# A change to a kernel

A Trainium2 kernel in Tile for eight cores. Each change is traced through the code before it is run; then its result is given, and at the end why.

## The inputs

From the reference program:

~~~python
kernel_name = 'mk_adaln_ffn_d1_seqx_r4_c4f3bc'
~~~

The reference program's inputs, by name, type and shape, before any split over the cores:

~~~text
x: bfloat16 [8, 256, 512]
cond_2048: bfloat16 [8, 512]
L0_cond_W_ih: bfloat16 [512, 1536]
L0_cond_W_hh: bfloat16 [512, 1536]
L0_cond_b_ih: bfloat16 [1536]
L0_cond_b_hh: bfloat16 [1536]
L0_ffn_w_gate: bfloat16 [512, 8]
L0_ffn_w_gate_up: bfloat16 [8, 512, 512]
L0_ffn_w_down: bfloat16 [8, 256, 512]
L0_ffn_w_sh_gate_up: bfloat16 [512, 2048]
L0_ffn_w_sh_down: bfloat16 [1024, 512]
~~~

## The kernel

This version passes the check below.

~~~python
from concourse import mybir
from concourse.masks import make_identity
from concourse.replica_groups import get_cc_xor_peer_info
A = mybir.AluOpType
F = mybir.ActivationFunctionType
BF = mybir.dt.bfloat16
F16 = mybir.dt.float16
F32 = mybir.dt.float32
SWEEPS = 7
GROUP = [list(range(8))]
def input_shard_spec():
    batch = ("core_a", "core_b", "hbm")
    return {"x": (batch, None, None), "cond_2048": (batch, None)}
def kernel(tc, ins, outs):
    nc = tc.nc
    out = outs[0]
    with tc.sbuf_pool(name="sb", bufs=1) as sb, tc.sbuf_pool(name="wk", bufs=2) as wk, tc.psum_pool(name="ps", bufs=1) as ps:
        def T(shape, dt, name):
            return sb.tile(shape, dt, name=name)
        def P(i, shape, name, dt=F32):
            return ps.tile(shape, dt, name=name, tag=f"b{i}")
        xn = T([128, 2, 512], BF, "xn")
        nc.sync.dma_start(out=xn[:], in_=ins["x"][0].rearrange("(i p) d -> p i d", p=128))
        bias2 = T([2, 1536], BF, "bias2")
        cn = T([4, 128], BF, "cn")
        nc.scalar.dma_start(out=cn[:], in_=ins["cond_2048"][0].rearrange("(k p) -> k p", p=128))
        nc.scalar.dma_start(out=bias2[0:1, :], in_=ins["L0_cond_b_hh"][None, :])
        nc.scalar.dma_start(out=bias2[1:2, :], in_=ins["L0_cond_b_ih"][None, :])
        wih = [[T([128, 2, 3, 256], BF, f"wih{q}{h}") for h in range(2)] for q in range(2)]
        wih_src = ins["L0_cond_W_ih"].rearrange("(h k p) (g q c) -> q h p k g c", h=2, p=128, g=3, q=2)
        for q in range(2):
            for h in range(2):
                for k in range(2):
                    nc.sync.dma_start(out=wih[q][h][:, k], in_=wih_src[q, h, :, k])
        whh = [T([128, 1536], BF, f"whh{k}") for k in range(4)]
        for k in range(4):
            nc.sync.dma_start(out=whh[k][:], in_=ins["L0_cond_W_hh"][k * 128:(k + 1) * 128, :])
        wg = T([128, 4, 8], BF, "wg")
        nc.sync.dma_start(out=wg[:], in_=ins["L0_ffn_w_gate"].rearrange("(k p) e -> p k e", p=128))
        wsg = T([128, 4, 2048], BF, "wsg")
        nc.sync.dma_start(out=wsg[:], in_=ins["L0_ffn_w_sh_gate_up"].rearrange("(k p) f -> p k f", p=128))
        wgu = [T([128, 4, 512], BF, f"wgu{e}") for e in range(8)]
        for e in range(8):
            nc.sync.dma_start(out=wgu[e][:], in_=ins["L0_ffn_w_gate_up"][e].rearrange("(k p) f -> p k f", p=128))
        wsd = T([128, 8, 512], BF, "wsd")
        nc.sync.dma_start(out=wsd[:], in_=ins["L0_ffn_w_sh_down"].rearrange("(i p) d -> p i d", p=128))
        wd = T([128, 16, 512], BF, "wd")
        nc.sync.dma_start(out=wd[:], in_=ins["L0_ffn_w_down"].rearrange("e (i p) d -> p (e i) d", p=128))
        ident = T([128, 128], BF, "ident")
        make_identity(nc, ident[:])
        ones2 = T([2, 256], BF, "ones2")
        nc.vector.memset(ones2[:], 1.0)
        sel_i = T([2, 256], BF, "sel_i")
        nc.vector.memset(sel_i[:], 1.0)
        nc.vector.memset(sel_i[0:1, :], 0.0)
        dl = [[T([128, 260], BF, f"dl{j}_{v}") for v in range(3)] for j in range(4)]
        for j in range(4):
            for v in range(2):
                nc.gpsimd.memset(dl[j][v][:, 1:2], 0.0)
        hf = [[T([128, 256], F16, f"hf{j}_{v}") for v in range(2)] for j in range(4)]
        hS = [T([128, 260], F16, f"hS{j}") for j in range(4)]
        hT = [t[:, 2:258] for t in hS]
        iota8 = T([128, 8], F32, "iota8")
        nc.gpsimd.iota(iota8[:], pattern=[[1, 8]], base=0, channel_multiplier=0, allow_small_or_imprecise_dtypes=True)
        warm = T([128, 512], BF, "warm")
        nc.vector.memset(warm[:], 1.0)
        wp = P(0, [128, 512], "wp")
        for i in range(8):
            nc.tensor.matmul(wp[:], lhsT=warm[:, 0:128], rhs=warm[:], start=True, stop=True, skip_group_check=True)
        tr = [P(6 + i, [128, 4, 128], f"tr{i}", BF) for i in range(2)]
        xT = T([128, 4, 256], BF, "xT")
        for i in range(2):
            for k in range(4):
                nc.tensor.transpose(tr[i][:, k, :], xn[:, i, k * 128:(k + 1) * 128], ident[:])
            nc.vector.tensor_copy(out=xT[:, :, i * 128:(i + 1) * 128], in_=tr[i][:])
        trc = P(5, [128, 4], "trc", BF)
        nc.tensor.transpose(trc[:], cn[:], ident[0:4, 0:4])
        h0 = T([128, 4], F32, "h0")
        nc.vector.tensor_copy(out=h0[:], in_=trc[:])
        for j in range(4):
            nc.vector.tensor_copy(out=dl[j][2][:, 1:2], in_=h0[:, j:j + 1])
            nc.vector.tensor_copy(out=hS[j][:, 1:2], in_=h0[:, j:j + 1])
        ga = [P(2 * j, [128, 2, 256], f"ga{j}") for j in range(4)]
        gb = [P(2 * j + 1, [128, 2, 256], f"gb{j}") for j in range(4)]
        def mm(o, w, r, start=False):
            nc.tensor.matmul(o, lhsT=w, rhs=r, start=start, stop=True, skip_group_check=True)
        def col(g, j):
            return slice(g * 512 + j * 128, g * 512 + (j + 1) * 128)
        def x_gates(pa, pb, j):
            q, c = j // 2, (j % 2) * 128
            for k in range(4):
                w = wih[q][k // 2]
                mm(pa[:, 0, :], w[:, k % 2, 0, c:c + 128], xT[:, k, :], start=(k == 0))
                mm(pb[:, 1, :], w[:, k % 2, 2, c:c + 128], xT[:, k, :], start=(k == 0))
                mm(pb[:, 0, :], w[:, k % 2, 1, c:c + 128], xT[:, k, :])
            mm(pa[:, 0, :], bias2[:, col(0, j)], ones2[:])
            mm(pa[:, 1, :], bias2[0:1, col(2, j)], ones2[0:1, :])
            mm(pb[:, 1, :], bias2[:, col(2, j)], sel_i[:])
            mm(pb[:, 0, :], bias2[:, col(1, j)], ones2[:])
        def h_gates(pa, pb, j, k, hk):
            mm(pa[:, 0, :], whh[k][:, col(0, j)], hk)
            mm(pa[:, 1, :], whh[k][:, col(2, j)], hk)
            mm(pb[:, 0, :], whh[k][:, col(1, j)], hk)
        for j in range(4):
            x_gates(ga[j], gb[j], j)
        i_n = [T([128, 256], F16, f"i_n{j}") for j in range(4)]
        def cell(pa, pb, xin, j, h):
            r = wk.tile([128, 256], F16, name="r")
            nc.scalar.activation(out=r[:], in_=pa[:, 0, :], func=F.Sigmoid)
            t1 = wk.tile([128, 256], F16, name="t1")
            nc.vector.tensor_tensor(out=t1[:], in0=r[:], in1=pa[:, 1, :], op=A.mult)
            t2 = wk.tile([128, 256], F16, name="t2")
            nc.vector.tensor_tensor(out=t2[:], in0=t1[:], in1=xin, op=A.add)
            z = wk.tile([128, 256], F16, name="z")
            nc.scalar.activation(out=z[:], in_=pb[:, 0, :], func=F.Sigmoid)
            zc = wk.tile([128, 256], F16, name="zc")
            nc.scalar.activation(out=zc[:], in_=pb[:, 0, :], func=F.Sigmoid, scale=-1.0)
            n = wk.tile([128, 256], F16, name="n")
            nc.scalar.activation(out=n[:], in_=t2[:], func=F.Tanh)
            b = wk.tile([128, 256], F16, name="b")
            nc.vector.tensor_tensor(out=b[:], in0=zc[:], in1=n[:], op=A.mult)
            nc.vector.tensor_tensor_scan(out=h, data0=z[:], data1=b[:], initial=h0[:, j:j + 1], op0=A.mult, op1=A.add)
        def slot(m, j, deltas):
            for k, d in deltas:
                h_gates(ga[j], gb[j], j, k, d[:, 1:257])
            if m == 0:
                nc.scalar.activation(out=i_n[j][:], in_=gb[j][:, 1, :], func=F.Copy)
            h = hT[j] if m == SWEEPS else hf[j][m % 2][:]
            cell(ga[j], gb[j], i_n[j][:], j, h)
            d = dl[j][2] if m == 0 else dl[j][m % 2]
            if m == 0:
                nc.gpsimd.tensor_copy(out=d[:, 2:258], in_=h)
            else:
                nc.gpsimd.tensor_tensor(out=d[:, 2:258], in0=h, in1=hf[j][(m - 1) % 2][:], op=A.subtract)
            return d
        hist = []
        applied = [[-1] * 4 for _ in range(4)]
        for m in range(SWEEPS + 1):
            for j in range(4):
                s = 4 * m + j
                ds = []
                if m > 0:
                    lag = 3 if m < SWEEPS else max(1, j + 1)
                    for s2 in range(max(0, s - 8), s - lag + 1):
                        if s2 > applied[j][s2 % 4]:
                            ds.append((s2 % 4, hist[s2]))
                            applied[j][s2 % 4] = s2
                hist.append(slot(m, j, ds))
        acts = T([128, 24, 256], BF, "acts")
        def gu_w(i, k, half):
            if i < 8:
                return wsg[:, k, half * 1024 + i * 128: half * 1024 + (i + 1) * 128]
            e, ii = divmod(i - 8, 2)
            return wgu[e][:, k, half * 256 + ii * 128: half * 256 + (ii + 1) * 128]
        def pair_mm(p, i, ks):
            for k in ks:
                for half in range(2):
                    mm(p[:, half, :], gu_w(i, k, half), hT[k], start=(k == 0 and half == 0))
        def pair_act(p, i, cb):
            sg = wk.tile([128, 256], BF, name="sg", bufs=4)
            nc.scalar.activation(out=sg[:], in_=p[:, 0, :], func=F.Silu)
            if cb is not None:
                sc = wk.tile([128, 256], BF, name="sc", bufs=4)
                nc.gpsimd.tensor_tensor(out=sc[:], in0=sg[:], in1=cb, op=A.mult)
                sg = sc
            nc.vector.tensor_tensor(out=acts[:, i, :], in0=sg[:], in1=p[:, 1, :], op=A.mult)
        lgs = T([128, 2, 8], F32, "lgs")
        comb = T([128, 2, 8], BF, "comb")
        m8 = T([128, 2, 8], F32, "m8")
        ix = T([128, 2, 8], mybir.dt.uint32, "ix")
        ixf = T([128, 2, 2], F32, "ixf")
        wt = T([128, 2, 2], F32, "wt")
        df = T([128, 2], F32, "df")
        th = T([128, 2], F32, "th")
        e1 = T([128, 2, 8], F32, "e1")
        e2 = T([128, 2, 8], F32, "e2")
        cbs = T([128, 8, 256], BF, "cbs")
        def router():
            lg = P(6, [128, 2, 8], "lg")
            for i in range(2):
                for k in range(4):
                    mm(lg[:, i, :], hT[k][:, i * 128:(i + 1) * 128], wg[:, k, :], start=(i == 0 and k == 0))
            nc.vector.tensor_copy(out=lgs[:], in_=lg[:])
            for i in range(2):
                nc.vector.max(out=m8[:, i, :], in_=lgs[:, i, :])
            for i in range(2):
                nc.vector.max_index(out=ix[:, i, :], in_max=m8[:, i, :], in_values=lgs[:, i, :])
            nc.vector.tensor_tensor(out=df[:], in0=m8[:, :, 0], in1=m8[:, :, 1], op=A.subtract)
            nc.scalar.activation(out=th[:], in_=df[:], func=F.Tanh, scale=0.5)
            nc.vector.tensor_copy(out=ixf[:], in_=ix[:, :, 0:2])
            nc.vector.tensor_scalar(wt[:, :, 0], th[:], 0.5, 0.5, A.mult, A.add)
            nc.vector.tensor_scalar(wt[:, :, 1], th[:], -0.5, 0.5, A.mult, A.add)
            for i in range(2):
                nc.vector.tensor_scalar(e1[:, i, :], iota8[:], ixf[:, i, 0:1], wt[:, i, 0:1], A.is_equal, A.mult)
                nc.vector.tensor_scalar(e2[:, i, :], iota8[:], ixf[:, i, 1:2], wt[:, i, 1:2], A.is_equal, A.mult)
            nc.vector.tensor_tensor(out=comb[:], in0=e1[:], in1=e2[:], op=A.add)
        def ffn_up(extra=None):
            pr = [P(i, [128, 2, 256], f"pp{i}") for i in range(6)]
            for i in range(6):
                pair_mm(pr[i], i, (0, 1, 2))
            router()
            for i in range(6):
                pair_mm(pr[i], i, (3,))
                pair_act(pr[i], i, None)
            for i in range(6, 8):
                p = P(i % 6, [128, 2, 256], "pp")
                pair_mm(p, i, range(4))
                pair_act(p, i, None)
            for q in range(4):
                cp = P(6 + q % 2, [128, 2, 256], "cp")
                for ee in range(2):
                    for i in range(2):
                        mm(cp[:, ee, i * 128:(i + 1) * 128], comb[:, i, 2 * q + ee:2 * q + ee + 1].broadcast_to([128, 128]), ident[:], start=(ee == 0 and i == 0))
                nc.scalar.activation(out=cbs[:, 2 * q:2 * q + 2, :], in_=cp[:], func=F.Copy)
            for i in range(8, 24):
                p = P(i % 6, [128, 2, 256], "pp")
                pair_mm(p, i, range(4))
                pair_act(p, i, cbs[:, (i - 8) // 2, :])
                if i == 11 and extra is not None:
                    extra()
        ones1 = T([128, 1], BF, "ones1")
        nc.vector.memset(ones1[:], 1.0)
        nrm = T([128, 2, 2], F32, "nrm")
        okb = T([128, 2], BF, "okb")
        def squares(deltas):
            return [sq_t(src) for j in range(4) for src in (deltas[j], hT[j])]
        def sq_t(src):
            sq = wk.tile([128, 256], BF, name="sq", bufs=8)
            nc.gpsimd.tensor_tensor(out=sq[:], in0=src, in1=src, op=A.mult)
            return sq
        def unconverged(sqs, flag):
            p = P(7, [128, 2, 2], "nrmp")
            for n, sq in enumerate(sqs):
                for i in range(2):
                    mm(p[:, i, n % 2:n % 2 + 1], sq[:, i * 128:(i + 1) * 128], ones1[:], start=(n == 0 and i == 0))
            nc.vector.tensor_copy(out=nrm[:], in_=p[:])
            nc.vector.scalar_tensor_tensor(out=okb[:], in0=nrm[:, :, 0], scalar=65536.0, in1=nrm[:, :, 1], op0=A.mult, op1=A.is_le)
            cnt = P(7, [1, 1], "cnt")
            for i in range(2):
                mm(cnt[:], okb[:, i:i + 1], ones1[:], start=(i == 0))
            nc.vector.tensor_scalar(flag[:], cnt[:], -1.0, 256.0, A.mult, A.add)
        def sweep(last_h=None):
            for j in range(4):
                pa = P(2 * (j % 2), [128, 2, 256], "fa")
                pb = P(2 * (j % 2) + 1, [128, 2, 256], "fb")
                x_gates(pa, pb, j)
                for k in range(4):
                    h_gates(pa, pb, j, k, hS[k][:, 1:257])
                xin = wk.tile([128, 256], F16, name="xin")
                nc.scalar.activation(out=xin[:], in_=pb[:, 1, :], func=F.Copy)
                h = hT[j]
                if last_h is not None:
                    h = hf[j][0][:]
                cell(pa, pb, xin[:], j, h)
                if last_h is not None:
                    nc.vector.tensor_tensor(out=dl[j][0][:, 2:258], in0=h, in1=hT[j], op=A.subtract)
                    nc.vector.tensor_copy(out=hT[j], in_=h)
        pieces = [(0, 0, 512), (1, 0, 256), (1, 256, 512)]
        def down(n):
            i, a, b = pieces[n]
            o = P(6 + n % 2, [128, b - a], "od")
            for c in range(24):
                mm(o[:], acts[:, c, i * 128:(i + 1) * 128], wsd[:, c, a:b] if c < 8 else wd[:, c - 8, a:b], start=(c == 0))
            nc.vector.tensor_tensor(out=mine[n][:], in0=o[:], in1=xn[:, i, a:b], op=A.add)
        mine = [T([128, b - a], BF, f"mine{n}") for n, (i, a, b) in enumerate(pieces)]
        every = [T([128, 8, b - a], BF, f"every{n}") for n, (i, a, b) in enumerate(pieces)]
        flag = T([1, 1], mybir.dt.int32, "flag")
        flag2 = T([1, 1], mybir.dt.int32, "flag2")
        sqs = squares([hist[4 * SWEEPS + j][:, 2:258] for j in range(4)])
        ffn_up(lambda: unconverged(sqs, flag))
        down(0)
        bad = nc.values_load(flag[0:1, 0:1], min_val=0, max_val=256)
        with tc.If(bad > 0):
            with tc.For_i(0, 5, 1):
                sweep()
            sweep(last_h=True)
            unconverged(squares([dl[j][0][:, 2:258] for j in range(4)]), flag2)
            bad2 = nc.values_load(flag2[0:1, 0:1], min_val=0, max_val=256)
            with tc.If(bad2 > 0):
                with tc.For_i(0, 256, 1):
                    sweep()
            ffn_up()
            down(0)
        arrive = sum(bin(get_cc_xor_peer_info(r, r).peer_dma_mask).count("1") for r in range(1, 8))
        with tc.collective(replica_groups=GROUP, shared_outs=[e[:] for e in every], sems=len(pieces)) as cc:
            for n, (i, a, b) in enumerate(pieces):
                if n:
                    down(n)
                for arm in tc.SwitchCoreId([mybir.EngineType.Pool, mybir.EngineType.SP]):
                    rank = arm.logical % 8
                    if rank:
                        to = get_cc_xor_peer_info(arm.logical, rank, node_id_4=arm.node_id_4)
                        cc.remote_dma(every[n][:, rank, :], mine[n][:], remote_sem=cc.sems[n], pid=to.peer_pid,
                                      routing_id=to.peer_routing_id, dma_engine_mask=to.peer_dma_mask)
                    else:
                        if n == 0:
                            cc.wait_entry_barrier(synchronizes=[e[:] for e in every])
                        rows = slice(i * 128, (i + 1) * 128)
                        nc.sync.dma_start(out=out[0, rows, a:b], in_=mine[n][:])
                        cc.wait_inc(cc.sems[n], arrive, acquire=[every[n][:]])
                        nc.sync.dma_start(out=out[1:8, rows, a:b].rearrange("r p d -> p r d"), in_=every[n][:, 1:8, :])
~~~

## The check

Each version is built for the chip and then run in the instruction-level simulator with its race detector on. The run must end, and the outputs must be finite and agree with the reference within bounds. A version can fail by a data race, a semaphore race, a deadlock, NaN or inf, wrong values, a read of memory that it has not written, or a refusal by the build. The simulator fills memory that was never written with NaN and refuses most reads of bytes that still belong to an earlier tile. Tile gives a tile its slot at its first write; tiles of one tag take their slots in the order in which the code first writes them, while other ready work may be reordered; a deadlock over slots is found when the kernel is built.

## Change 1, to the kernel above

~~~diff
--- before.py
+++ after.py
@@ -6,7 +6,7 @@
 BF = mybir.dt.bfloat16
 F16 = mybir.dt.float16
 F32 = mybir.dt.float32
-SWEEPS = 7
+SWEEPS = 6
 GROUP = [list(range(8))]
 def input_shard_spec():
     batch = ("core_a", "core_b", "hbm")
@@ -48,15 +48,15 @@
         nc.sync.dma_start(out=wd[:], in_=ins["L0_ffn_w_down"].rearrange("e (i p) d -> p (e i) d", p=128))
         ident = T([128, 128], BF, "ident")
         make_identity(nc, ident[:])
-        ones2 = T([2, 256], BF, "ones2")
+        ones2 = T([2, 128], BF, "ones2")
         nc.vector.memset(ones2[:], 1.0)
-        sel_i = T([2, 256], BF, "sel_i")
+        sel_i = T([2, 128], BF, "sel_i")
         nc.vector.memset(sel_i[:], 1.0)
         nc.vector.memset(sel_i[0:1, :], 0.0)
-        dl = [[T([128, 260], BF, f"dl{j}_{v}") for v in range(3)] for j in range(4)]
+        dl = [[[T([128, 132], BF, f"dl{j}_{v}_{w}") for w in range(3)] for v in range(2)] for j in range(4)]
         for j in range(4):
-            for v in range(2):
-                nc.gpsimd.memset(dl[j][v][:, 1:2], 0.0)
+            nc.gpsimd.memset(dl[j][0][0][:, 1:2], 0.0)
+            nc.gpsimd.memset(dl[j][0][1][:, 1:2], 0.0)
         hf = [[T([128, 256], F16, f"hf{j}_{v}") for v in range(2)] for j in range(4)]
         hS = [T([128, 260], F16, f"hS{j}") for j in range(4)]
         hT = [t[:, 2:258] for t in hS]
@@ -78,74 +78,78 @@
         h0 = T([128, 4], F32, "h0")
         nc.vector.tensor_copy(out=h0[:], in_=trc[:])
         for j in range(4):
-            nc.vector.tensor_copy(out=dl[j][2][:, 1:2], in_=h0[:, j:j + 1])
+            nc.vector.tensor_copy(out=dl[j][0][2][:, 1:2], in_=h0[:, j:j + 1])
             nc.vector.tensor_copy(out=hS[j][:, 1:2], in_=h0[:, j:j + 1])
-        ga = [P(2 * j, [128, 2, 256], f"ga{j}") for j in range(4)]
-        gb = [P(2 * j + 1, [128, 2, 256], f"gb{j}") for j in range(4)]
         def mm(o, w, r, start=False):
             nc.tensor.matmul(o, lhsT=w, rhs=r, start=start, stop=True, skip_group_check=True)
         def col(g, j):
             return slice(g * 512 + j * 128, g * 512 + (j + 1) * 128)
-        def x_gates(pa, pb, j):
+        def x_gates(p, j, v):
             q, c = j // 2, (j % 2) * 128
+            xs = slice(v * 128, (v + 1) * 128)
             for k in range(4):
                 w = wih[q][k // 2]
-                mm(pa[:, 0, :], w[:, k % 2, 0, c:c + 128], xT[:, k, :], start=(k == 0))
-                mm(pb[:, 1, :], w[:, k % 2, 2, c:c + 128], xT[:, k, :], start=(k == 0))
-                mm(pb[:, 0, :], w[:, k % 2, 1, c:c + 128], xT[:, k, :])
-            mm(pa[:, 0, :], bias2[:, col(0, j)], ones2[:])
-            mm(pa[:, 1, :], bias2[0:1, col(2, j)], ones2[0:1, :])
-            mm(pb[:, 1, :], bias2[:, col(2, j)], sel_i[:])
-            mm(pb[:, 0, :], bias2[:, col(1, j)], ones2[:])
-        def h_gates(pa, pb, j, k, hk):
-            mm(pa[:, 0, :], whh[k][:, col(0, j)], hk)
-            mm(pa[:, 1, :], whh[k][:, col(2, j)], hk)
-            mm(pb[:, 0, :], whh[k][:, col(1, j)], hk)
+                for g, o in ((0, 0), (1, 1), (2, 3)):
+                    mm(p[:, o, :], w[:, k % 2, g, c:c + 128], xT[:, k, xs], start=(k == 0 and g == 0))
+            mm(p[:, 0, :], bias2[:, col(0, j)], ones2[:])
+            mm(p[:, 1, :], bias2[:, col(1, j)], ones2[:])
+            mm(p[:, 2, :], bias2[0:1, col(2, j)], ones2[0:1, :])
+            mm(p[:, 3, :], bias2[:, col(2, j)], sel_i[:])
+        def h_gates(p, j, k, hk):
+            mm(p[:, 2, :], whh[k][:, col(2, j)], hk)
+            mm(p[:, 0, :], whh[k][:, col(0, j)], hk)
+            mm(p[:, 1, :], whh[k][:, col(1, j)], hk)
+        ga = [[P(2 * j + v, [128, 4, 128], f"ga{j}{v}") for v in range(2)] for j in range(4)]
         for j in range(4):
-            x_gates(ga[j], gb[j], j)
-        i_n = [T([128, 256], F16, f"i_n{j}") for j in range(4)]
-        def cell(pa, pb, xin, j, h):
-            r = wk.tile([128, 256], F16, name="r")
-            nc.scalar.activation(out=r[:], in_=pa[:, 0, :], func=F.Sigmoid)
-            t1 = wk.tile([128, 256], F16, name="t1")
-            nc.vector.tensor_tensor(out=t1[:], in0=r[:], in1=pa[:, 1, :], op=A.mult)
-            t2 = wk.tile([128, 256], F16, name="t2")
-            nc.vector.tensor_tensor(out=t2[:], in0=t1[:], in1=xin, op=A.add)
-            z = wk.tile([128, 256], F16, name="z")
-            nc.scalar.activation(out=z[:], in_=pb[:, 0, :], func=F.Sigmoid)
-            zc = wk.tile([128, 256], F16, name="zc")
-            nc.scalar.activation(out=zc[:], in_=pb[:, 0, :], func=F.Sigmoid, scale=-1.0)
-            n = wk.tile([128, 256], F16, name="n")
+            for v in range(2):
+                x_gates(ga[j][v], j, v)
+        i_n = [[T([128, 128], F16, f"i_n{j}{v}") for v in range(2)] for j in range(4)]
+        def cell(p, xin, h, before, add):
+            rz = wk.tile([128, 2, 128], F16, name="rz", bufs=4)
+            nc.scalar.activation(out=rz[:], in_=p[:, 0:2, :], func=F.Sigmoid)
+            t1 = wk.tile([128, 128], F16, name="t1", bufs=4)
+            nc.vector.tensor_tensor(out=t1[:], in0=rz[:, 0, :], in1=p[:, 2, :], op=A.mult)
+            t2 = wk.tile([128, 128], F16, name="t2", bufs=4)
+            add.tensor_tensor(out=t2[:], in0=t1[:], in1=xin, op=A.add)
+            zc = wk.tile([128, 128], F16, name="zc", bufs=4)
+            nc.scalar.activation(out=zc[:], in_=p[:, 1, :], func=F.Sigmoid, scale=-1.0)
+            n = wk.tile([128, 128], F16, name="n", bufs=4)
             nc.scalar.activation(out=n[:], in_=t2[:], func=F.Tanh)
-            b = wk.tile([128, 256], F16, name="b")
+            b = wk.tile([128, 128], F16, name="b", bufs=4)
             nc.vector.tensor_tensor(out=b[:], in0=zc[:], in1=n[:], op=A.mult)
-            nc.vector.tensor_tensor_scan(out=h, data0=z[:], data1=b[:], initial=h0[:, j:j + 1], op0=A.mult, op1=A.add)
-        def slot(m, j, deltas):
+            nc.vector.tensor_tensor_scan(out=h, data0=rz[:, 1, :], data1=b[:], initial=before, op0=A.mult, op1=A.add)
+        def state(m, j):
+            return hT[j] if m == SWEEPS else hf[j][m % 2][:]
+        def slot(m, j, v, deltas):
+            p = ga[j][v]
             for k, d in deltas:
-                h_gates(ga[j], gb[j], j, k, d[:, 1:257])
+                h_gates(p, j, k, d[:, 1:129])
             if m == 0:
-                nc.scalar.activation(out=i_n[j][:], in_=gb[j][:, 1, :], func=F.Copy)
-            h = hT[j] if m == SWEEPS else hf[j][m % 2][:]
-            cell(ga[j], gb[j], i_n[j][:], j, h)
-            d = dl[j][2] if m == 0 else dl[j][m % 2]
+                nc.scalar.activation(out=i_n[j][v][:], in_=p[:, 3, :], func=F.Copy)
+            h = state(m, j)
+            cell(p, i_n[j][v][:], h[:, v * 128:(v + 1) * 128], h[:, 127:128] if v else h0[:, j:j + 1], ADD[v])
+            d = dl[j][v][2 if m == 0 else m % 2]
+            new = h[:, v * 127:(v + 1) * 128]
             if m == 0:
-                nc.gpsimd.tensor_copy(out=d[:, 2:258], in_=h)
+                nc.gpsimd.tensor_copy(out=d[:, 2 - v:130], in_=new)
             else:
-                nc.gpsimd.tensor_tensor(out=d[:, 2:258], in0=h, in1=hf[j][(m - 1) % 2][:], op=A.subtract)
+                nc.gpsimd.tensor_tensor(out=d[:, 2 - v:130], in0=new, in1=hf[j][(m - 1) % 2][:, v * 127:(v + 1) * 128], op=A.subtract)
             return d
-        hist = []
+        ADD = (nc.vector, nc.gpsimd)
+        hist = [[], []]
         applied = [[-1] * 4 for _ in range(4)]
         for m in range(SWEEPS + 1):
             for j in range(4):
                 s = 4 * m + j
-                ds = []
+                todo = []
                 if m > 0:
-                    lag = 3 if m < SWEEPS else max(1, j + 1)
+                    lag = 1 if m == SWEEPS and j == 0 else 2
                     for s2 in range(max(0, s - 8), s - lag + 1):
                         if s2 > applied[j][s2 % 4]:
-                            ds.append((s2 % 4, hist[s2]))
+                            todo.append(s2)
                             applied[j][s2 % 4] = s2
-                hist.append(slot(m, j, ds))
+                for v in range(2):
+                    hist[v].append(slot(m, j, v, [(s2 % 4, hist[v][s2]) for s2 in todo]))
         acts = T([128, 24, 256], BF, "acts")
         def gu_w(i, k, half):
             if i < 8:
@@ -176,7 +180,7 @@
         e2 = T([128, 2, 8], F32, "e2")
         cbs = T([128, 8, 256], BF, "cbs")
         def router():
-            lg = P(6, [128, 2, 8], "lg")
+            lg = P(7, [128, 2, 8], "lg")
             for i in range(2):
                 for k in range(4):
                     mm(lg[:, i, :], hT[k][:, i * 128:(i + 1) * 128], wg[:, k, :], start=(i == 0 and k == 0))
@@ -194,7 +198,7 @@
                 nc.vector.tensor_scalar(e1[:, i, :], iota8[:], ixf[:, i, 0:1], wt[:, i, 0:1], A.is_equal, A.mult)
                 nc.vector.tensor_scalar(e2[:, i, :], iota8[:], ixf[:, i, 1:2], wt[:, i, 1:2], A.is_equal, A.mult)
             nc.vector.tensor_tensor(out=comb[:], in0=e1[:], in1=e2[:], op=A.add)
-        def ffn_up(extra=None):
+        def ffn_up(banks, extra=None):
             pr = [P(i, [128, 2, 256], f"pp{i}") for i in range(6)]
             for i in range(6):
                 pair_mm(pr[i], i, (0, 1, 2))
@@ -207,7 +211,7 @@
                 pair_mm(p, i, range(4))
                 pair_act(p, i, None)
             for q in range(4):
-                cp = P(6 + q % 2, [128, 2, 256], "cp")
+                cp = P(banks[q % len(banks)], [128, 2, 256], "cp")
                 for ee in range(2):
                     for i in range(2):
                         mm(cp[:, ee, i * 128:(i + 1) * 128], comb[:, i, 2 * q + ee:2 * q + ee + 1].broadcast_to([128, 128]), ident[:], start=(ee == 0 and i == 0))
@@ -223,11 +227,15 @@
         nrm = T([128, 2, 2], F32, "nrm")
         okb = T([128, 2], BF, "okb")
         def squares(deltas):
-            return [sq_t(src) for j in range(4) for src in (deltas[j], hT[j])]
-        def sq_t(src):
-            sq = wk.tile([128, 256], BF, name="sq", bufs=8)
-            nc.gpsimd.tensor_tensor(out=sq[:], in0=src, in1=src, op=A.mult)
-            return sq
+            sqs = []
+            for j in range(4):
+                sq = wk.tile([128, 256], BF, name="sq", bufs=8)
+                for v in range(2):
+                    nc.gpsimd.tensor_tensor(out=sq[:, v * 128:(v + 1) * 128], in0=deltas[j][v], in1=deltas[j][v], op=A.mult)
+                sh = wk.tile([128, 256], BF, name="sh", bufs=8)
+                nc.gpsimd.tensor_tensor(out=sh[:], in0=hT[j], in1=hT[j], op=A.mult)
+                sqs += [sq, sh]
+            return sqs
         def unconverged(sqs, flag):
             p = P(7, [128, 2, 2], "nrmp")
             for n, sq in enumerate(sqs):
@@ -239,53 +247,56 @@
             for i in range(2):
                 mm(cnt[:], okb[:, i:i + 1], ones1[:], start=(i == 0))
             nc.vector.tensor_scalar(flag[:], cnt[:], -1.0, 256.0, A.mult, A.add)
-        def sweep(last_h=None):
+        def sweep(last=False):
             for j in range(4):
-                pa = P(2 * (j % 2), [128, 2, 256], "fa")
-                pb = P(2 * (j % 2) + 1, [128, 2, 256], "fb")
-                x_gates(pa, pb, j)
-                for k in range(4):
-                    h_gates(pa, pb, j, k, hS[k][:, 1:257])
-                xin = wk.tile([128, 256], F16, name="xin")
-                nc.scalar.activation(out=xin[:], in_=pb[:, 1, :], func=F.Copy)
-                h = hT[j]
-                if last_h is not None:
-                    h = hf[j][0][:]
-                cell(pa, pb, xin[:], j, h)
-                if last_h is not None:
-                    nc.vector.tensor_tensor(out=dl[j][0][:, 2:258], in0=h, in1=hT[j], op=A.subtract)
+                for v in range(2):
+                    p = P(v, [128, 4, 128], "fa")
+                    x_gates(p, j, v)
+                    for k in range(4):
+                        h_gates(p, j, k, hS[k][:, 1 + v * 128:129 + v * 128])
+                    xin = wk.tile([128, 128], F16, name="xin")
+                    nc.scalar.activation(out=xin[:], in_=p[:, 3, :], func=F.Copy)
+                    h = hf[j][0][:] if last else hT[j]
+                    half = slice(v * 128, (v + 1) * 128)
+                    cell(p, xin[:], h[:, half], h[:, 127:128] if v else h0[:, j:j + 1], nc.vector)
+                    if last:
+                        nc.vector.tensor_tensor(out=fd[:, j, half], in0=h[:, half], in1=hT[j][:, half], op=A.subtract)
+                if last:
                     nc.vector.tensor_copy(out=hT[j], in_=h)
+        fd = T([128, 4, 256], BF, "fd")
         pieces = [(0, 0, 512), (1, 0, 256), (1, 256, 512)]
-        def down(n):
+        def down(n, o=None):
             i, a, b = pieces[n]
-            o = P(6 + n % 2, [128, b - a], "od")
+            if o is None:
+                o = P(6 + n % 2, [128, b - a], "od")
             for c in range(24):
                 mm(o[:], acts[:, c, i * 128:(i + 1) * 128], wsd[:, c, a:b] if c < 8 else wd[:, c - 8, a:b], start=(c == 0))
-            nc.vector.tensor_tensor(out=mine[n][:], in0=o[:], in1=xn[:, i, a:b], op=A.add)
+            return o
         mine = [T([128, b - a], BF, f"mine{n}") for n, (i, a, b) in enumerate(pieces)]
         every = [T([128, 8, b - a], BF, f"every{n}") for n, (i, a, b) in enumerate(pieces)]
         flag = T([1, 1], mybir.dt.int32, "flag")
         flag2 = T([1, 1], mybir.dt.int32, "flag2")
-        sqs = squares([hist[4 * SWEEPS + j][:, 2:258] for j in range(4)])
-        ffn_up(lambda: unconverged(sqs, flag))
-        down(0)
+        sqs = squares([[hist[v][4 * SWEEPS + j][:, 2:130] for v in range(2)] for j in range(4)])
+        ffn_up((6, 7), lambda: unconverged(sqs, flag))
+        o = down(0)
         bad = nc.values_load(flag[0:1, 0:1], min_val=0, max_val=256)
         with tc.If(bad > 0):
             with tc.For_i(0, 5, 1):
                 sweep()
-            sweep(last_h=True)
-            unconverged(squares([dl[j][0][:, 2:258] for j in range(4)]), flag2)
+            sweep(last=True)
+            unconverged(squares([[fd[:, j, v * 128:(v + 1) * 128] for v in range(2)] for j in range(4)]), flag2)
             bad2 = nc.values_load(flag2[0:1, 0:1], min_val=0, max_val=256)
             with tc.If(bad2 > 0):
                 with tc.For_i(0, 256, 1):
                     sweep()
-            ffn_up()
-            down(0)
+            ffn_up((7,))
+            down(0, o)
         arrive = sum(bin(get_cc_xor_peer_info(r, r).peer_dma_mask).count("1") for r in range(1, 8))
         with tc.collective(replica_groups=GROUP, shared_outs=[e[:] for e in every], sems=len(pieces)) as cc:
             for n, (i, a, b) in enumerate(pieces):
                 if n:
-                    down(n)
+                    o = down(n)
+                nc.vector.tensor_tensor(out=mine[n][:], in0=o[:], in1=xn[:, i, a:b], op=A.add)
                 for arm in tc.SwitchCoreId([mybir.EngineType.Pool, mybir.EngineType.SP]):
                     rank = arm.logical % 8
                     if rank:
~~~

### Trace

1. The diff in order.
 - `SWEEPS` goes from 7 to 6.
 - `ones2` and `sel_i` shrink to [2,128]. `dl` becomes [j][v][w] with 132 columns, and the zero memsets cover only v=0, w=0 and 1. `h0` goes to `dl[j][0][2]`.
 - `x_gates` and `h_gates` pack four gates of 128 tokens into one bank. `ga[j][v]` takes tag b{2j+v}.
 - `cell` uses wk tags rz, t1, t2, zc, n and b with bufs=4. Its scan takes `before`, and its add runs on an engine passed in.
 - `slot` works on halves. `hist` is kept per v, and the lag changes.
 - `router` uses b7, and `ffn_up` takes `banks`.
 - `squares` has tags sq and sh.
 - `sweep` uses b0 and b1, with a new tile `fd`.
 - `down` returns `o` and may reuse one. The residual add moves into the collective loop.

2. Bank layout. [128,4,128] fp32 is 4*128*4 = 2048 bytes, exactly one bank. The only start is `start=(k == 0 and g == 0)`, on columns 0..127. The Trainium skill's PSUM page says a first_mm clears the bits of the whole 2 KiB bank for the quadrants written. So at k=0 the writes to o=1 and o=3 find clear bits and overwrite. The bias write to `p[:, 2, :]` also overwrites. No second start follows in that tile, and `h_gates` adds to slots 0, 1 and 2, all set. Nothing is left to stale bits.

3. Do the gate roles move correctly? g=0 goes to slot 0 (r), g=1 to slot 1 (z), and x's g=2 to slot 3. Slot 2 gets bias row 0, which is b_hh. `sel_i` has row 0 zero and row 1 one, so slot 3 gets b_ih. `cell` takes the sigmoid of `p[:, 0:2, :]`, multiplies rz[:,0] by p[:,2], adds xin (slot 3), and uses rz[:,1] as z. The roles agree with the old ones.

4. Half shapes. For v=0, `h[:, 0:128]` goes to `d[:, 2:130]`, 128 columns each. For v=1, `h[:, 127:256]` goes to `d[:, 1:130]`, 129 columns each. Matmuls read `d[:, 1:129]`: v=0 gives h0 or zero followed by h[0..126], and v=1 gives h[127..254]. That is the state shifted by one.

 Who writes column 1 of `dl[j][1][w]`, which no memset touches? The GpSimd write starting at `2 - v` = 1 does, for w=2 at m=0 and for w=m%2 later, before that delta is read. For v=0, columns 1 of w=0 and w=1 are memset and w=2 gets h0. Closed.

5. The scan's carry. For v=1 the initial is `h[:, 127:128]`, F16, written by the v=0 scan of the same slot, which the code issues first. Both are VectorE instructions. The Trainium skill's VectorE page warns that a same-engine read-after-write needs a semaphore, and here both accesses are tracked tile accesses, so the dependency is generated. Is an F16 scalar legal? The same page lets a [P,1] operand be read at its own dtype and converted on load. Whether the builder's scan has a narrower check is not printed, so a small risk stays. Rounding the carry to F16 matches the stored state. Operands all start at partition 0.

6. Loop trips for `hist`.
 - m=0, s=0..3: nothing is applied.
 - s=4: lag 2 gives s2 = 0..2. s=5 gives 0..3, s=6 gives 0..4, s=7 gives 0..5.
 - s=8 (j=0): 3..6. Middle, s=17 (j=1): previously applied up to 11, so 12..15.
 - Last sweep: s=24 with lag 1 gives 19..23. s=25 gives 20..23, s=26 gives 21..24, s=27 gives 22..25.

 Every index is below s, so `hist[v][s2]` exists for both v. Each sweep-5 delta (20..23) reaches all four j. The j=2 and j=3 slots now also use final-sweep deltas, which is a Gauss-Seidel step towards the same fixed point.

7. Is a delta overwritten too early? A buffer with m≥1 is rewritten at s2+8. The oldest read is s-5, so no reader comes after the rewrite. The m=0 buffer w=2 is never rewritten. `hf[j][(m-1)%2]` is still intact when delta m is formed, and is rewritten in sweep m+1 at the earliest. The last deltas sit in w=0 (6%2) and stay until `squares`.

8. The GpSimd add. `add.tensor_tensor(out=t2, in0=t1, in1=xin)` has only SBUF tiles, so the rule that GpSimd cannot touch PSUM is not met. The multiply reading `p[:, 2, :]` stays on VectorE with one PSUM input. GpSimd's element addresses are multiples of 2 bytes for 2-byte data, which is legal. Writes to t2 alternate between engines, but each tile has one writer and a tracked reader.

9. Slots. The tile order on b7 is tr1, ga[3][1], lg, cp (q=1,3), nrmp, cnt. On b6 it is tr0, ga[3][0], cp (q=0,2), od. Each predecessor's last reader precedes the next first write in the code. Tag sq holds 4 live tiles and sh 4, with 8 slots each. The wk tags with bufs=4 hold short-lived tiles.

10. `o` now lives across the `If`. Could the fallback need b6 while `o` holds it? The fallback sweeps use b0 and b1, `unconverged` uses b7, router uses b7, pr and pp use b0..b5, and `ffn_up((7,))` puts every cp in b7. `down(0, o)` writes the same tile with start at c=0, so it replaces the first result. No tile inside asks for b6. Afterwards n=0 reads `o`; n=1 uses b7; n=2 uses b6 after the n=0 add. No cycle forms.

11. The collective. `mine[0]` is written by the moved add before the arms read it. For n=1 and 2 `o = down(n)` comes first, then the add. `arrive` and the waits are unchanged, and `remote_dma` reads a tracked tile.

12. Fallback sweep. `hS[k][:, 1 + v*128:129 + v*128]` reads 1..128 and 129..256, inside 260. Column 129 is hT column 127, so v=1 sees the new v=0 value: again the same fixed point. With `last`, all of `fd[:, j, half]` is written for 4 j and 2 halves before `squares`. `fd` and `ADD` are bound before any call. `hT[j]` is copied only after both halves.

13. `squares`: sqs alternates sq, sh, matching `n % 2`. It reads `d[:, 2:130]`, exactly 128 new states per half, both halves written.

14. Fewer sweeps: does accuracy fall? Lag 2 instead of 3 brings fresher deltas. The flag still requires 65536 times the delta's sum of squares to be at most the state's sum of squares per token, else the fallback runs. A converged run has a relative last step under 1/256, the same bound as before. A router choice flipping near a tie is possible but bounded by the same test.

15. Space. dl is 24*264 = 6336 against 6240, sh adds 4096, fd adds 2048, while ones2, sel_i and xin shrink. The total of the tiles is near 175 KiB, well under the roughly 208 KiB usable.

16. Weighing. No certain fault appears. The riskiest new access is the F16 `initial` at `h[:, 127:128]`; it closes on the preceding v=0 scan that writes column 127 and on the pointer-scalar rule. Next is the PSUM tile `o` across the `If`, closed by `ffn_up((7,))`. The residual doubts are a builder check on the scan and the numerical margin of six sweeps. The forecast is that the version passes.

Verdict before the run: it passes the check (chance of passing: 86 in 100).

### Result

The version passed the check.

## Why change 1 passed

A near version deadlocked:

~~~text
concourse.bass_interp.DeadlockException: Deadlock detected!
Tile lg_3444 (needed by I-3445, InstMatmult from kernel.py::84) is waiting for a slot of tag 'b6' of pool 'ps' (bufs=1); all of that tag's slots are held by od_2212.
Tile sg_3611 (needed by I-3612, InstActivation from kernel.py::165) is waiting for a slot of tag 'sg' (without tag= or offset=, a tile's tag is its name) of pool 'wk' (bufs=4); all of that tag's slots are held by sg_3555, sg_3569, sg_3583, sg_3597.
Tile pp_3630 (needed by I-3631, InstMatmult from kernel.py::84) is waiting for a slot of tag 'b2' of pool 'ps' (bufs=1); all of that tag's slots are held by pp_3546.
[cut]
~~~

From that version to this one:

~~~diff
--- before.py
+++ after.py
@@ -181,5 +181,5 @@
         cbs = T([128, 8, 256], BF, "cbs")
         def router():
-            lg = P(6, [128, 2, 8], "lg")
+            lg = P(7, [128, 2, 8], "lg")
             for i in range(2):
                 for k in range(4):
@@ -199,5 +199,5 @@
                 nc.vector.tensor_scalar(e2[:, i, :], iota8[:], ixf[:, i, 1:2], wt[:, i, 1:2], A.is_equal, A.mult)
             nc.vector.tensor_tensor(out=comb[:], in0=e1[:], in1=e2[:], op=A.add)
-        def ffn_up(extra=None):
+        def ffn_up(banks, extra=None):
             pr = [P(i, [128, 2, 256], f"pp{i}") for i in range(6)]
             for i in range(6):
@@ -212,5 +212,5 @@
                 pair_act(p, i, None)
             for q in range(4):
-                cp = P(6 + q % 2, [128, 2, 256], "cp")
+                cp = P(banks[q % len(banks)], [128, 2, 256], "cp")
                 for ee in range(2):
                     for i in range(2):
@@ -278,5 +278,5 @@
         flag2 = T([1, 1], mybir.dt.int32, "flag2")
         sqs = squares([[hist[v][4 * SWEEPS + j][:, 2:130] for v in range(2)] for j in range(4)])
-        ffn_up(lambda: unconverged(sqs, flag))
+        ffn_up((6, 7), lambda: unconverged(sqs, flag))
         o = down(0)
         bad = nc.values_load(flag[0:1, 0:1], min_val=0, max_val=256)
@@ -290,5 +290,5 @@
                 with tc.For_i(0, 256, 1):
                     sweep()
-            ffn_up()
+            ffn_up((7,))
             down(0, o)
         arrive = sum(bin(get_cc_xor_peer_info(r, r).peer_dma_mask).count("1") for r in range(1, 8))
~~~

The place most likely to break is the PSUM tile `o`. The change moves the residual add out of `down` to a point after `tc.If(bad > 0)`, so `o = down(0)`, tag b6 in a pool with bufs=1, keeps its slot through the whole `If`. Its last reader is `in0=o[:]` in the collective loop.

Every tile first written inside the `If` must therefore avoid b6. In this version they do: the sweeps use b0 and b1, `pp` tiles b0 to b5, `lg = P(7, ...)` and the norm tiles b7, `ffn_up((7,))` sends all four `cp` tiles to b7, and `down(0, o)` writes into the held tile instead of asking for another.

The near version had `lg = P(6, ...)` and `cp = P(6 + q % 2, ...)`. Its message says `lg_3444` waits for tag 'b6', held by `od_2212`. The release of `od` needs the add after the `If`, and the `If` cannot finish without `lg`. `cp` at q=0 and q=2 would likely have met the same slot. The waits on 'sg' and 'b2' are likely consequences, through `comb` and the products that need it. The deciding rule is in the message: with bufs=1 a tag's next tile waits until its holder is released.

On a chip. No chip run of this version is shown, and a pass in the simulator leaves that open.

The trace in hindsight. The forecast was right. Step 10 decided it: it lists the tags used inside the `If` and finds none on b6.

Step 7's "The oldest read is s-5" holds for the buffers with m≥1, which are the ones rewritten. It does not hold for every delta: s=7 applies 0..5, where 0 is s-7, but that delta is in the w=2 buffer, which is never rewritten. The conclusion of the step stands.

Step 12 says too much with "so v=1 sees the new v=0 value". In `sweep` that holds without `last` only for k up to j, and with `last` only for k below j: for k above j `hS[k]` has not yet been updated in this sweep, and with `last` `hT[j]` is copied after both halves. The fixed point is the same either way.

Step 9, "The tile order on b7 is tr1, ga[3][1], lg, cp (q=1,3), nrmp, cnt", leaves out od of `down(1)`, the `If` tiles and the `cp` tiles of `ffn_up((7,))`.

Step 15's total of 175 KiB is not summed on the page. The pass settles its doubts about the F16 `initial` and the build's checks; the fallback's numerical path is not shown to have run.

To carry over. When a change keeps a tile of a bufs=1 tag alive across a Tile `If` because its last reader now stands after it, list the tag of every tile first written inside the `If`, helper functions included, and check that none asks for the held slot.
